# A change to a kernel

A Trainium2 kernel in raw Bass. Each change is traced through the code before it is run; then its result is given, and at the end why.

## The inputs

The reference program's inputs, by name, type and shape:

~~~text
x: float32 [8, 512, 256]
cond_1024: float32 [8, 256]
L0_cond_router_W: float32 [512, 8]
L0_cond_router_bias: float32 [8]
L0_cond_w1: float32 [256, 512]
L0_cond_w3: float32 [256, 512]
L0_cond_w2: float32 [512, 256]
L0_cond_W1e: float32 [8, 256, 256]
L0_cond_W2e: float32 [8, 256, 256]
L1_cond_Wxz: float32 [256, 256]
L1_cond_bxz: float32 [256]
L1_cond_Whz: float32 [256, 256]
L1_cond_bhz: float32 [256]
L1_cond_Wxr: float32 [256, 256]
L1_cond_bxr: float32 [256]
L1_cond_Whr: float32 [256, 256]
L1_cond_bhr: float32 [256]
L1_cond_Wxh: float32 [256, 256]
L1_cond_bxh: float32 [256]
L1_cond_Whh: float32 [256, 256]
L1_cond_bhh: float32 [256]
L1_cond_Whq: float32 [256, 256]
L1_cond_bhq: float32 [256]
~~~

## The kernel

This version passes the check below. Parts that the changes do not touch are left out, as marked.

~~~python
import concourse.bass as bass
from concourse import mybir
from contextlib import ExitStack
def moe_then_gru(nc, x, cond, router_w, router_b, w1, w3, w2, we1, we2,
                 wxz, bxz, whz, bhz, wxr, bxr, whr, bhr, wxh, bxh, whh, bhh, whq, bhq, out):
    F32 = mybir.dt.float32
    F32R = mybir.dt.float32r
    ALU = mybir.AluOpType
    ACT = mybir.ActivationFunctionType
    AX = mybir.AxisListType
    B, T, C = x.shape
    P = 128
    TS = P // B
    NT = T // TS
    KC = C // P
    HS = w1.shape[1]
    NE = we1.shape[0]
    HE = we1.shape[2]
    NSH = HS // P
    NUP = NSH + NE
    NDN = 1 + NE
    HRING = NE // 2
    NG = 4
    GW = C // NG
    Q = 32
    NI = GW // Q
    GATES = 3
    RW = GATES * GW
    TOP_K = 2
    SHARE = 1.0 / (1 + TOP_K)
    HALF = TS // 2
    ctx = ExitStack()
    with ctx:
        def sb(name, shape, dtype=F32):
            return ctx.enter_context(nc.sbuf_tensor(name, shape, dtype))
        def sem(name):
            return ctx.enter_context(nc.semaphore(name))
        x_all = sb("x_all", [P, NT, C])
        xT_all = sb("xT_all", [P, NT, KC, P])
        cond_tok = sb("cond_tok", [P, C])
        condT = sb("condT", [P, KC, P])
# ... lines 42 to 48 left out
        gru_raw = sb("gru_raw", [P, 11, KC, C])
        raw = [gru_raw[:, r, :, :] for r in range(7)]
        ordered = {r: gru_raw[:, 7 + i, :, :] for i, r in enumerate((1, 3, 5, 6))}
        we2_raw = gru_raw[:, 0:NE, :, :]
        we2_high = sb("we2_high", [P, NE, HE // P, C], F32R)
        we2_low = sb("we2_low", [P, NE, HE // P, C], F32R)
        wxT = sb("wxT", [P, KC, NG, GATES, GW])
        whT = sb("whT", [P, GATES, NI, C])
        wqT = sb("wqT", [P, NI, C])
        bias_x = sb("bias_x", [P, NG, GATES, GW])
        bias_h = sb("bias_h", [P, NG, GATES, GW])
        bias_q = sb("bias_q", [P, C])
        ident = sb("ident", [P, P])
# ... lines 62 to 85 left out
        x1T = sb("x1T", [P, KC, P])
        spent = gru_raw[:, :, :, :].rearrange("p r o c -> p (r o c)")
        xs = spent[:, 0:TS * RW].rearrange("p (t c) -> p t c", t=TS)
        spent = spent[:, TS * RW:]
        xproj = spent[:, 0:NG * RW].rearrange("p (j c) -> p j c", j=NG)
        spent = spent[:, NG * RW:]
        x_res, y_bias, y_out = (spent[:, i * C:(i + 1) * C] for i in range(3))
        yst = spent[:, 3 * C:3 * C + NI * P].rearrange("p (i t) -> p i t", i=NI)
        h0_rows = sb("h0_rows", [P, NI, Q])
        t_r = sb("t_r", [P, NI, Q])
        t_z = sb("t_z", [P, NI, Q])
        t_h = sb("t_h", [P, NI, Q])
        t_rT = sb("t_rT", [P, NI, Q])
        t_zT = sb("t_zT", [P, NI, Q])
        rhT = sb("rhT", [P, NI, B])
        h0T = sb("h0T", [P, NI, Q])
        factors = sb("factors", [P, NI, B, 2])
        terms = sb("terms", [P, NI, Q, 2])
        hist = sb("hist", [P, TS, NI, B, 2])
        bank = [ctx.enter_context(nc.psum_tensor(f"bank{i}", [P, 512], F32)) for i in range(8)]
        r_ps, zc_ps = bank[0], bank[1]
        up_ps = bank[2:5]
        dn_ps = bank[5:7]
        misc = bank[7]
        tr_ps = bank[0:4]
        lg_ps = bank[4:6]
        by_token = nc.dram_tensor("gate_inputs_by_token", [P, NG, RW], F32, kind="Internal").ap()
        ld_x = [sem(f"ld_x{h}") for h in range(2)]
        ld_router = sem("ld_router")
        ld_gru = sem("ld_gru")
        ld_bias = sem("ld_bias")
        ld_w13 = sem("ld_w13")
        ld_w2 = sem("ld_w2")
        ld_we1 = sem("ld_we1")
        ld_we2 = [sem(f"ld_we2_{part}") for part in range(3)]
        ident0 = sem("ident0")
        ident_ready = sem("ident_ready")
        consts_ready = sem("consts_ready")
        ordered_done = sem("ordered_done")
        tr_done = sem("tr_done")
        tr_act = sem("tr_act")
        tr_dve = sem("tr_dve")
        rw_zeroed = sem("rw_zeroed")
        rw_ready = sem("rw_ready")
        lg_done = sem("lg_done")
        lgT_ready = sem("lgT_ready")
        logits_done = sem("logits_done")
        logits_ready = sem("logits_ready")
        score_ready = sem("score_ready")
        gates_ready = sem("gates_ready")
        dve_setup = sem("dve_setup")
        bias_ready = sem("bias_ready")
        xT_loaded = sem("xT_loaded")
        xg_loaded = sem("xg_loaded")
        up_done = sem("up_done")
        sig_done = sem("sig_done")
        silu_done = sem("silu_done")
        shared_ready = sem("shared_ready")
        gelu_ready = sem("gelu_ready")
        dn_done = sem("dn_done")
        acc_done = sem("acc_done")
# ... lines 147 to 154 left out
        bits_set = sem("bits_set")
        we2_high_ready = sem("we2_high_ready")
        we2_split = sem("we2_split")
        xs_zeroed = sem("xs_zeroed")
        low_ready = sem("low_ready")
        seeded_r = sem("seeded_r")
        seeded_zc = sem("seeded_zc")
        hT_ready = sem("hT_ready")
        r_done = sem("r_done")
        z_done = sem("z_done")
        c_done = sem("c_done")
        tr_ready = sem("tr_ready")
        tz_ready = sem("tz_ready")
        th_ready = sem("th_ready")
        trT_done = sem("trT_done")
        tzT_done = sem("tzT_done")
        a_ready = sem("a_ready")
        thT_done = sem("thT_done")
        rhT_ready = sem("rhT_ready")
        yst_ready = sem("yst_ready")
        y_done = sem("y_done")
        kept_busy = sem("kept_busy")
        x_res_loaded = sem("x_res_loaded")
        y_bias_done = sem("y_bias_done")
        y_ready = sem("y_ready")
        out_stored = sem("out_stored")
        XG = NT * KC // 4
        TG = NT // (2 * NG)
        WORDER = [(0, "x", 0), (2, "x", 1), (4, "x", 2), (1, "h", 0), (3, "h", 1), (5, "h", 2), (6, "q", 0)]
        WSCALE = {"x": [1.0, 1.0, 1.0], "h": [1.0, 1.0, 0.5], "q": [1.0]}
        WGROUPS = [(r, kind, gate, k) for r, kind, gate in WORDER for k in range(KC)]
        NTR = XG + 1 + len(WGROUPS)
        LG_AFTER = XG + GATES * KC
        gru_w = [wxr, whr, wxz, whz, wxh, whh, whq]
        gate_bx = [bxr, bxz, bxh]
        gate_bh = [bhr, bhz, bhh]
        LDX, LDR, LDG = 16 * B, 16 * (2 + B), 16 * (7 + NG)
        LDB = 16 * (2 * GATES * 1 + 1)
        def evacuate(m):
            src = tr_ps[m % 4]
            if m < XG:
                n = 4 // KC
                return xT_all[:, m * n:(m + 1) * n, :, :].rearrange("p n k t -> p (n k t)"), src[:, 0:512], 1.0
            if m == XG:
                return condT[:, :, :].rearrange("p k t -> p (k t)"), src[:, 0:C], 1.0
            _, kind, gate, k = WGROUPS[m - XG - 1]
            s = WSCALE[kind][gate]
            if kind == "x":
                return wxT[:, k, :, gate, :], src[:, 0:C].rearrange("p (j n) -> p j n", j=NG), s
            if kind == "h":
                return whT[:, gate, k, :], src[:, 0:C], s
            return wqT[:, k, :], src[:, 0:C], s
        lgT = [a[:, :, :].rearrange("p u t -> p (u t)") for a in (hid, hid_full)]
        XP_STEP = 2
        Y_STEP = XP_STEP + KC * GATES
        OUT_STEP = 12
        UNITS = [~0, 0, ~1, 1, ~2, 2, ~3, 3] + list(range(NSH, NE))
        UP_MM = 2 * KC
        UP_COUNT1 = [1, 1, 0, 0, 0, 0, 0, 0, 0, 0, 0, 0, 0, 0, 1, 0]
        UP_COUNT2 = [4, 4, 4, 4, 3, 2, 2, 2, 2, 2, 2, 4, 4, 4, 2, 0]
        SHARED = NE
        GROUPS = [0, 1, 2, SHARED] + list(range(3, NE))
        HB = HE // P
        PARTS = [(k, part) for k in range(HB) for part in ("high high", "high low")] + [(k, "low high") for k in range(HB)]
        DN_MM = [(g, k, part) for g, e in enumerate(GROUPS)
                 for k, part in ([(k, "whole") for k in range(NSH)] if e == SHARED else PARTS)]
        DN_COUNT1 = [0, 0, 0, 0, 0, 0, 0, 0, 0, 0, 1, 1, 5, 5, 2, 4]
        DN_COUNT2 = [0, 0, 0, 0, 2, 4, 4, 4, 4, 1, 1, 0, 0, 0, 4, 8]
        def plan(counts1, counts2):
            gap1, gap2, placed = [], [], 0
            for count1, count2 in zip(counts1, counts2):
                gap1.append(range(placed, placed + count1))
                gap2.append(range(placed + count1, placed + count1 + count2))
                placed += count1 + count2
            return gap1, gap2, placed
        UP_GAP1, UP_GAP2, placed = plan(UP_COUNT1, UP_COUNT2)
        assert placed == NUP * UP_MM
        DN_GAP1, DN_GAP2, placed = plan(DN_COUNT1, DN_COUNT2)
        DN_REST = range(placed, len(DN_MM))
        ACT_GAP1 = {2: [1], 4: [3], 7: [5], 11: [7], 12: [8], 13: [9], 14: [10]}
        ACT_GAP2 = {0: [0], 2: [2], 4: [4], 8: [6], 14: [11]}
        SILU_GAP1 = {1: [(0, 0)], 3: [(1, 0)], 5: [(2, 0)], 9: [(3, 0)]}
        SILU_GAP2 = {1: [(0, 1)], 3: [(1, 1)], 5: [(2, 1)], 9: [(3, 1)]}
        LOW_GAP1 = {15: 7}
        LOW_GAP2 = {2: 0, 4: 1, 7: 2, 11: 3, 12: 4, 13: 5, 14: 6}
        ADD_GAP2 = {6: 0, 8: 1, 10: 2, 11: 3, 13: 4, 14: 5, 15: 6}
        WE2_PARTS = [slice(0, 3), slice(3, 7), slice(7, NE)]
        EARLY = 4
        SPLIT_STEP = 3
        def stages(n):
            return 0 <= n < NT, n + 2 < NT, 0 <= n + 1 < NT, 0 <= n - 1 < NT
        def iterations(eng, body):
            for n in (-2, -1, 0, 1):
                body(n, *stages(n), n + 3 < NT)
            with eng.Fori(2, NT - 3) as i:
                body(i, True, True, True, True, True)
            for n in range(NT - 3, NT + 1):
                body(n, *stages(n), n + 3 < NT)
        def dn_bank(g):
            return misc if g == NDN - 1 else dn_ps[g % 2]
        def above(n, least):
            return n >= least if isinstance(n, int) else True
        block = ctx.enter_context(nc.Block())
        @block.sync
        def _(sp):
            for h in range(2):
                for b in range(B):
                    sp.dma_start(x_all[b * TS:(b + 1) * TS, h * NT // 2:(h + 1) * NT // 2, :],
                                 x[b, h * T // 2:(h + 1) * T // 2, :].rearrange("(n t) c -> t n c", t=TS)).then_inc(ld_x[h], 16)
            sp.dma_start(rw_sb[:, :, :], router_w.rearrange("(k p) e -> p k e", p=P)).then_inc(ld_router, 16)
            sp.dma_start(rbias[:, :], router_b.rearrange("(a e) -> a e", a=1).to_broadcast([P, NE])).then_inc(ld_router, 16)
            for b in range(B):
                sp.dma_start(cond_tok[b * TS:(b + 1) * TS, :],
                             cond[b:b + 1, :].to_broadcast([TS, C])).then_inc(ld_router, 16)
            for r in range(7):
                sp.dma_start(raw[r][:, :, :], gru_w[r].rearrange("(o p) c -> p o c", p=P)).then_inc(ld_gru, 16)
            sp.wait_ge(consts_ready, 1)
            for j in range(NG):
                sp.dma_start(h0_rows[Q * j:Q * j + B, :, :], cond[:, GW * j:GW * (j + 1)].rearrange("b (i q) -> b i q", i=NI)).then_inc(ld_gru, 16)
            sp.wait_ge(tr_act, 1)
            sp.dma_start(xT_cur[:, :, :], xT_all[:, 0, :, :]).then_inc(xT_loaded, 16)
            sp.dma_start(w1_sb[:, :, :], w1.rearrange("(k p) h -> p k h", p=P)).then_inc(ld_w13, 16)
            sp.dma_start(w3_sb[:, :, :], w3.rearrange("(k p) h -> p k h", p=P)).then_inc(ld_w13, 16)
            sp.dma_start(we1_sb[:, :, :, :], we1.rearrange("e (k p) h -> p e k h", p=P)).then_inc(ld_we1, 16)
            sp.wait_ge(ordered_done, len(ordered) * KC)
            sp.wait_ge(tr_done, LG_AFTER + 1)
            for part, experts in enumerate(WE2_PARTS):
                if experts.stop > len(raw):
                    sp.wait_ge(tr_done, NTR)
                sp.dma_start(we2_raw[:, experts, :, :], we2[experts].rearrange("e (k p) c -> p e k c", p=P)).then_inc(ld_we2[part], 16)
            for gate in range(GATES):
                for dst, src in ((bias_x, gate_bx[gate]), (bias_h, gate_bh[gate])):
                    sp.dma_start(dst[:, :, gate, :], src.rearrange("(a j n) -> a j n", a=1, j=NG)
                                 .to_broadcast([P, NG, GW])).then_inc(ld_bias, 16)
            sp.dma_start(bias_q[:, :], bhq.rearrange("(a c) -> a c", a=1).to_broadcast([P, C])).then_inc(ld_bias, 16)
            sp.dma_start(w2_sb[:, :, :], w2.rearrange("(k p) c -> p k c", p=P)).then_inc(ld_w2, 16)
            def gate_rows(half, done):
                for j in range(NG):
                    src = by_token[:, j, :].rearrange("(b t) c -> b t c", b=B)[:, half * HALF:(half + 1) * HALF, :]
                    sp.dma_start(xs[Q * j:Q * j + B, half * HALF:(half + 1) * HALF, :], src).then_inc(done, 16)
            def body(n, scan, moe, proj, outs, more):
                if moe:
                    if above(n, -1):
                        sp.wait_ge(acc_done, NDN * (n + 2))
                    sp.dma_start(x_cur[:, :], x_all[:, bass.ds(n + 2, 1), :].rearrange("p a c -> p (a c)")).then_inc(xg_loaded, 16)
                    sp.wait_ge(gates_ready, 2 if above(n, EARLY - 2) else 1)
                    sp.dma_start(gates_cur[:, :], gates_all[:, bass.ds(n + 2, 1), :].rearrange("p a c -> p (a c)")).then_inc(xg_loaded, 16)
                if proj:
                    sp.wait_ge(acc_done, NDN * (n + 2))
                    sp.dma_start(x_all[:, bass.ds(n + 1, 1), :].rearrange("p a c -> p (a c)"), x1_cur[:, :]).then_inc(x1_stored, 16)
                if outs:
                    if above(n, 2):
                        sp.wait_ge(y_ready, n - 1)
                    if not proj:
                        sp.wait_ge(x1_stored, 16 * n)
                    sp.dma_start(x_res[:, :], x_all[:, bass.ds(n - 1, 1), :].rearrange("p a c -> p (a c)")).then_inc(x_res_loaded, 16)
                if proj:
                    sp.wait_ge(xp_ready, GATES * (n + 2))
                    sp.dma_start(by_token, xproj[:, :, :]).then_inc(xp_stored, 16)
                    sp.wait_ge(xp_stored, 16 * (n + 2))
# ... lines 315 to 320 left out
                if more:
                    sp.wait_ge(up_done, NUP * (n + 3))
                    sp.dma_start(xT_cur[:, :, :], xT_all[:, bass.ds(n + 3, 1), :, :].rearrange("p a k t -> p (a k) t")).then_inc(xT_loaded, 16)
                if proj:
                    if scan:
                        sp.wait_ge(seeded_zc, TS * (n + 1))
                    gate_rows(1, xs_second)
            def out_tile(n):
                return out[:, bass.ds(n * TS, TS), :]
            iterations(sp, body)
            sp.wait_ge(out_stored, 16 * NT)
        @block.gpsimd
        def _(pool):
            pool.memset(h0_rows[:, :, :], 0.0).then_inc(ident0, 1)
            pool.memset(ident[:, :], 0.0).then_inc(ident0, 1)
            pool.wait_ge(ident0, 2)
            pool.affine_select(out=ident[:, :], in_=ident[:, :], compare_op=ALU.not_equal, fill=1.0, base=0,
                               pattern=[[-1, P]], channel_multiplier=1).then_inc(ident_ready, 1)
            for e in range(NE):
                pool.memset(rank[:, e:e + 1], float(NE - e)).then_inc(ident0, 1)
            pool.memset(zeros[:, :], 0.0).then_inc(ident0, 1)
            pool.memset(factors[:, :, :, :], 0.0).then_inc(ident0, 1)
            pool.wait_ge(ident0, 2 + NE + 2)
            pool.drain().then_inc(consts_ready, 1)
            pool.wait_ge(ld_gru, LDG)
            for r, w in ordered.items():
                for o in range(KC):
                    pool.tensor_copy(w[:, o, :].rearrange("p (i j c) -> p i j c", i=NI, j=NG),
                                     raw[r][:, o, :].rearrange("p (j i c) -> p i j c", j=NG, i=NI)).then_inc(ordered_done, 1)
            pool.wait_ge(we2_split, NE)
            pool.memset(xs, 0.0).then_inc(xs_zeroed, 1)
        @block.scalar
        def _(act):
            for m in range(0, NTR, 2):
                act.wait_ge(tr_done, m + 1)
                dst, src, s = evacuate(m)
                act.activation(dst, src, ACT.Copy, scale=s).then_inc(tr_act, 1)
                if m == XG:
                    act.wait_ge(lg_done, 1)
                    act.activation(lgT[0], lg_ps[0][:, :], ACT.Copy).then_inc(lgT_ready, 1)
                if m == LG_AFTER:
                    act.wait_ge(logits_ready, 1)
                    act.activation(score[:, :, :], logits[:, :, :], ACT.Sigmoid).then_inc(score_ready, 1)
            def consume_up(n, place):
                u, ps = UNITS[place], up_ps[place % len(up_ps)]
                act.wait_ge(up_done, NUP * (n + 2) + place + 1)
                if u < 0:
                    act.activation(sig[:, ~u, :], ps[:, 0:P], ACT.Tanh, scale=0.5).then_inc(sig_done, 1)
                else:
                    if u >= 2 or above(n, -1):
                        act.wait_ge(low_ready, NE * (n + 2) + u - 1)
                    act.activation(hid_full[:, u % 2, :], ps[:, 0:2 * P], ACT.Gelu)
                    act.activation(hid_high[:, u % HRING, :], ps[:, 0:2 * P], ACT.Gelu).then_inc(gelu_ready, 1)
            def seed(n, s, ps, cols, used, done):
                if isinstance(n, int) and n == 0 and s == 0:
                    act.wait_ge(bits_set, 2)
                else:
                    act.wait_ge(used, NI * (TS * n + s))
                act.activation(ps[:, 0:cols.stop - cols.start], xs[:, s, cols], ACT.Copy).then_inc(done, 1)
            def seed_r(n, s):
                seed(n, s, r_ps, slice(0, GW), tr_ready, seeded_r)
            def seed_zc(n, s):
                seed(n, s, zc_ps, slice(GW, RW), th_ready, seeded_zc)
            def body(n, scan, moe, proj, outs, more):
                for s in range(TS):
                    after = (n, s + 1) if s + 1 < TS and scan else (n + 1, 0) if s + 1 == TS and proj else None
                    if scan:
                        act.wait_ge(r_done, TS * n + s + 1)
                        for i in range(NI):
                            act.activation(t_r[:, i, :], r_ps[:, i * Q:(i + 1) * Q], ACT.Tanh, scale=0.5).then_inc(tr_ready, 1)
                    if scan:
                        act.wait_ge(z_done, TS * n + s + 1)
                        act.activation(t_z[:, :, :].rearrange("p i q -> p (i q)"), zc_ps[:, 0:GW], ACT.Tanh, scale=0.5).then_inc(tz_ready, 1)
                    if after:
                        seed_r(*after)
# ... lines 396 to 404 left out
                    if scan:
                        act.wait_ge(c_done, TS * n + s + 1)
                        for i in range(NI):
                            act.activation(t_h[:, i, :], zc_ps[:, GW + i * Q:GW + (i + 1) * Q], ACT.Tanh, scale=-1.0).then_inc(th_ready, 1)
                    if scan and s == HALF - 2:
                        act.wait_ge(xs_second, 16 * NG * (n + 1))
                    if proj and s == TS - 2:
                        act.wait_ge(xs_first, 16 * NG * (n + 2))
                    if after:
                        seed_zc(*after)
                    if moe:
                        for u in ACT_GAP2.get(s, []):
                            consume_up(n, u)
                    if isinstance(n, int) and n == -2 and 0 <= s - SPLIT_STEP < NE:
                        e = s - SPLIT_STEP
                        for part, experts in enumerate(WE2_PARTS):
                            if e == experts.start:
                                act.wait_ge(ld_we2[part], 16)
                        act.activation(we2_high[:, e, :, :], we2_raw[:, e, :, :], ACT.Copy).then_inc(we2_high_ready, 1)
                    if proj and s == XP_STEP - 1:
                        act.wait_ge(x1T_done, n + 2)
                        act.activation(x1T[:, :, :].rearrange("p k t -> p (k t)"), misc[:, 0:C], ACT.Copy)\
                           .then_inc(x1T_ready, 1)
            iterations(act, body)
        @block.vector
        def _(dve):
            chain = [0]
            def link(ins):
                chain[0] += 1
                ins.then_inc(dve_setup, 1)
                dve.wait_ge(dve_setup, chain[0])
            dve.memset(rw_wide[:, :, :], 0.0).then_inc(rw_zeroed, 1)
            def over_tiles(a, tiles):
                return a.rearrange("p (a e) -> p a e", a=1).to_broadcast([P, tiles.stop - tiles.start, NE])
            def over_experts(a):
                return a.rearrange("p (n a) -> p n a", a=1).to_broadcast([P, a.shape[-1], NE])
            for m in range(1, NTR, 2):
                dve.wait_ge(tr_done, m + 1)
                dst, src, s = evacuate(m)
                dve.tensor_scalar(dst, src, s, None, ALU.mult).then_inc(tr_dve, 1)
                if m == XG - 1:
                    dve.wait_ge(ld_router, LDR)
                    dve.wait_ge(rw_zeroed, 1)
                    for k in range(KC):
                        dve.tensor_copy(rw_wide[:, k, 0:NE], rw_sb[:, k, :]).then_inc(rw_ready, 1)
                    dve.wait_ge(lg_done, 2)
                    dve.tensor_copy(lgT[1], lg_ps[1][:, :]).then_inc(lgT_ready, 1)
                if m == LG_AFTER - 1:
                    dve.wait_ge(logits_done, 1)
                    link(dve.tensor_copy(rbase[:, :], misc[:, NT * NE:(NT + 1) * NE]))
                    dve.tensor_tensor(logits[:, :, :], misc[:, 0:NT * NE].rearrange("p (n e) -> p n e", e=NE),
                                      over_tiles(rbase[:, :], slice(0, NT)), ALU.add).then_inc(logits_ready, 1)
            dve.wait_ge(ld_gru, LDG)
            link(dve.transpose(h0T[:, :, :].rearrange("p i q -> p (i q)"), h0_rows[:, :, :].rearrange("p i q -> p (i q)")))
            for i in range(NI):
                dve.tensor_copy(hist[:, TS - 1, i, :, 1], h0T[:, i, 0:B]).then_inc(hT_ready, 1)
            def score_tiles(tiles):
                dve.wait_ge(consts_ready, 1)
                dve.wait_ge(score_ready, 1)
                link(dve.tensor_tensor(sel[:, tiles, :], score[:, tiles, :], over_tiles(rbias[:, :], tiles), ALU.add))
            def find_best(tiles):
                link(dve.tensor_reduce(best[:, tiles], sel[:, tiles, :], AX.X, ALU.max))
                link(dve.tensor_tensor(hit[:, tiles, :], sel[:, tiles, :], over_experts(best[:, tiles]), ALU.is_equal))
                link(dve.tensor_tensor(hit[:, tiles, :], hit[:, tiles, :], over_tiles(rank[:, :], tiles), ALU.mult))
            def choose(k, tiles):
                link(dve.tensor_reduce(best[:, tiles], hit[:, tiles, :], AX.X, ALU.max))
                link(dve.tensor_tensor(first[:, tiles, :], hit[:, tiles, :], over_experts(best[:, tiles]), ALU.is_equal))
                if k == 0:
                    link(dve.tensor_copy(mask[:, tiles, :], first[:, tiles, :]))
                    link(dve.scalar_tensor_tensor(sel[:, tiles, :], first[:, tiles, :], -1e30, sel[:, tiles, :], ALU.mult, ALU.add))
                else:
                    link(dve.tensor_tensor(mask[:, tiles, :], mask[:, tiles, :], first[:, tiles, :], ALU.add))
            def sum_chosen(tiles):
                link(dve.tensor_tensor(score[:, tiles, :], score[:, tiles, :], mask[:, tiles, :], ALU.mult))
                link(dve.tensor_reduce(den[:, tiles], score[:, tiles, :], AX.X, ALU.add))
                link(dve.tensor_scalar(okay[:, tiles], den[:, tiles], 1e-9, None, ALU.is_gt))
                link(dve.tensor_scalar(rden[:, tiles], den[:, tiles], 1e-9, None, ALU.add))
                link(dve.reciprocal(rden[:, tiles], rden[:, tiles]))
                link(dve.scalar_tensor_tensor(rden[:, tiles], rden[:, tiles], SHARE, okay[:, tiles], ALU.mult, ALU.mult))
                link(dve.tensor_scalar(okay[:, tiles], okay[:, tiles], -SHARE / TOP_K, SHARE / TOP_K, ALU.mult, ALU.add))
            def make_gates(tiles):
                link(dve.tensor_tensor(score[:, tiles, :], score[:, tiles, :], over_experts(rden[:, tiles]), ALU.mult))
                link(dve.tensor_tensor(mask[:, tiles, :], mask[:, tiles, :], over_experts(okay[:, tiles]), ALU.mult))
                dve.tensor_tensor(gates_all[:, tiles, :], score[:, tiles, :], mask[:, tiles, :], ALU.add).then_inc(gates_ready, 1)
# ... lines 489 to 495 left out
            def gate_biases():
                dve.wait_ge(ld_bias, LDB)
                dve.tensor_tensor(bias_x[:, :, :, :], bias_x[:, :, :, :], bias_h[:, :, :, :], ALU.add).then_inc(bias_ready, 1)
            late = slice(EARLY, NT)
            SETUP = {(-2, 15): gate_biases, (-1, 0): lambda: score_tiles(late),
# ... lines 501 to 503 left out
            def shared_hidden(n, u, second, scan):
                ps = up_ps[UNITS.index(~u) % len(up_ps)]
                if not second:
                    dve.wait_ge(sig_done, NSH * (n + 2) + u + 1)
                    dve.scalar_tensor_tensor(sig[:, u, :], sig[:, u, :], 1.0, ps[:, 0:P], ALU.add, ALU.mult)\
                       .then_inc(silu_done, 1)
                else:
                    if not scan:
                        dve.wait_ge(silu_done, NSH * (n + 2) + u + 1)
                    dve.tensor_tensor(hid[:, u, :], sig[:, u, :], ps[:, P:2 * P], ALU.mult).then_inc(shared_ready, 1)
            def split_low(n, e):
                dve.wait_ge(gelu_ready, NE * (n + 2) + e + 1)
                dve.tensor_tensor(hid_low[:, e % HRING, :], hid_full[:, e % 2, :],
                                  hid_high[:, e % HRING, :].bitcast(F32), ALU.subtract).then_inc(low_ready, 1)
# ... lines 518 to 530 left out
            def add_bias(n, q):
                dve.wait_ge(xp_done, GATES * (n + 1) + q + 1)
                if isinstance(n, int) and n == -1:
                    dve.wait_ge(bias_ready, 1)
                else:
                    dve.wait_ge(xp_stored, 16 * (n + 1))
                    dve.wait_ge(xs_second, 16 * NG * (n + 1))
                    if q == GATES - 1:
                        dve.wait_ge(seeded_zc, TS * n + HALF)
                cols = slice(q * C, (q + 1) * C)
# ... lines 541 to 544 left out
            def finish_out(n):
                dve.wait_ge(y_done, n)
                if above(n, 2):
                    dve.wait_ge(y_ready, n - 1)
                dve.tensor_tensor(y_bias[:, :], misc[:, 0:C], bias_q[:, :], ALU.add).then_inc(y_bias_done, 1)
            def add_x1(n):
                dve.wait_ge(y_bias_done, n)
                dve.wait_ge(x_res_loaded, 16 * n)
                if above(n, 2):
                    dve.wait_ge(out_stored, 16 * (n - 1))
                dve.tensor_tensor(y_out[:, :], y_bias[:, :], x_res[:, :], ALU.add).then_inc(y_ready, 1)
# ... lines 556 to 593 left out
                    if proj and s >= XP_STEP and (s - XP_STEP) % 2 == 1 and s < Y_STEP:
                        add_bias(n, (s - XP_STEP) // 2)
                    if moe:
                        for u, second in SILU_GAP2.get(s, []):
                            shared_hidden(n, u, second, scan)
                    if outs and s == Y_STEP + NI - 1:
                        finish_out(n)
                    if outs and s == OUT_STEP:
                        add_x1(n)
                    if moe and s in LOW_GAP2:
                        split_low(n, LOW_GAP2[s])
                    if moe and s in ADD_GAP2:
                        accumulate(n, ADD_GAP2[s], scan)
                    if isinstance(n, int) and (n, s) in SETUP:
                        SETUP[n, s]()
                    if isinstance(n, int) and n == -2:
                        e = s - SPLIT_STEP
                        if 0 <= e < NE:
                            dve.wait_ge(we2_high_ready, e + 1)
                            dve.tensor_tensor(we2_low[:, e, :, :], we2_raw[:, e, :, :], we2_high[:, e, :, :].bitcast(F32), ALU.subtract)\
                               .then_inc(we2_split, 1)
            iterations(dve, body)
        @block.tensor
        def _(pe):
            pe.wait_ge(ident_ready, 1)
            pe.wait_ge(consts_ready, 1)
            def transposes(m):
                if m >= 4:
                    pe.wait_ge(tr_act if m % 2 == 0 else tr_dve, (m - 4) // 2 + 1)
                dst = tr_ps[m % 4]
                if m < XG:
                    blocks = [x_all[:, (4 * m + i) // KC, ((4 * m + i) % KC) * P:((4 * m + i) % KC + 1) * P] for i in range(4)]
                elif m == XG:
                    blocks = [cond_tok[:, k * P:(k + 1) * P] for k in range(KC)]
                else:
                    r, kind, gate, k = WGROUPS[m - XG - 1]
                    blocks = [(raw[r] if kind == "x" else ordered[r])[:, o, k * P:(k + 1) * P] for o in range(KC)]
                for i, blk in enumerate(blocks):
                    last = pe.transpose(dst[:, i * P:(i + 1) * P], blk, ident[:, :])
                last.then_inc(tr_done, 1)
            for h in range(2):
                pe.wait_ge(ld_x[h], LDX)
                for m in range(h * XG // 2, (h + 1) * XG // 2):
                    transposes(m)
            pe.wait_ge(ld_router, LDR)
            transposes(XG)
            pe.wait_ge(rw_ready, KC)
            pe.wait_ge(tr_act, XG // 2 + 1)
            pe.wait_ge(tr_dve, XG // 2)
            for h in range(2):
                for k in range(KC):
                    for j in range(NG):
                        first_tile = (h * NG + j) * TG
                        last = pe.matmul(lg_ps[h][Q * j:Q * (j + 1), :], rw_wide[:, k, :],
                                         xT_all[:, first_tile:first_tile + TG, k, :],
                                         start=(k == 0), stop=(k == KC - 1), tile_position=(0, Q * j), skip_group_check=True)
                last.then_inc(lg_done, 1)
            pe.wait_ge(ld_gru, LDG)
            for m in range(XG + 1, LG_AFTER + 1):
                transposes(m)
            for k in range(KC):
                pe.matmul(misc[:, NT * NE:(NT + 1) * NE], condT[:, k, :], rw_sb[:, KC + k, :], start=(k == 0), stop=(k == KC - 1))
            for h in range(2):
                pe.wait_ge(lgT_ready, h + 1)
                for i in range(TG):
                    last = pe.matmul(misc[:, 0:NT * NE].rearrange("p (h j i e) -> p h i j e", h=2, j=NG, i=TG)[:, h, i, :, :],
                                     lgT[h][:, i * P:(i + 1) * P],
                                     ident[:, :].rearrange("p (j q) -> p j q", j=NG)[:, :, 0:NE], start=True, stop=True)
            last.then_inc(logits_done, 1)
            pe.wait_ge(ordered_done, len(ordered) * KC)
            for m in range(LG_AFTER + 1, NTR):
                transposes(m)
            pe.wait_ge(tr_act, (NTR + 1) // 2)
            pe.wait_ge(tr_dve, NTR // 2)
            for p in (r_ps, zc_ps):
                pe.matmul(p[:, 0:2 * GW], zeros[:, :], zeros[:, 0:2 * GW], start=True, stop=True).then_inc(bits_set, 1)
            def up(n, m):
                place, half, k = m // UP_MM, m % UP_MM // KC, m % KC
                u, ring = UNITS[place], len(up_ps)
                if m % UP_MM == 0:
                    if place == 0:
                        pe.wait_ge(xT_loaded, 16 * (n + 3))
                        if isinstance(n, int) and n == -2:
                            pe.wait_ge(ld_w13, 32)
                            pe.wait_ge(ld_we1, 16)
                    if place >= ring:
                        before = UNITS[place - ring]
                        if before < 0:
                            pe.wait_ge(shared_ready, NSH * (n + 2) + ~before + 1)
                        else:
                            pe.wait_ge(gelu_ready, NE * (n + 2) + before + 1)
                    elif above(n, -1):
                        pe.wait_ge(gelu_ready, NE * (n + 1) + UNITS[place - ring] + 1)
                if u < 0:
                    w = (w1_sb, w3_sb)[half][:, k, ~u * P:(~u + 1) * P]
                else:
                    w = we1_sb[:, u, k, half * P:(half + 1) * P]
                last = pe.matmul(up_ps[place % ring][:, half * P:(half + 1) * P], w, xT_cur[:, k, :],
                                 start=(k == 0), stop=(k == KC - 1))
                if m % UP_MM == UP_MM - 1:
                    last.then_inc(up_done, 1)
            def down(n, m):
                g, k, part = DN_MM[m]
                e, ps = GROUPS[g], dn_bank(g)
                first = m == 0 or DN_MM[m - 1][0] != g
                last = m + 1 == len(DN_MM) or DN_MM[m + 1][0] != g
                if first:
                    if g == 0 and above(n, -1):
# ... lines 702 to 722 left out
            def free_misc(n, proj, outs):
                if outs:
                    pe.wait_ge(y_bias_done, n)
                elif proj:
                    pe.wait_ge(xp_ready, GATES * (n + 2))
                else:
                    pe.wait_ge(logits_ready, 1)
            def transpose_x1(n):
                pe.wait_ge(acc_done, NDN * (n + 2))
                for k in range(KC):
                    last = pe.transpose(misc[:, k * P:(k + 1) * P], x1_cur[:, k * P:(k + 1) * P], ident[:, :])
                last.then_inc(x1T_done, 1)
            def project(n, q, k):
                if k == 0:
                    if q == 0:
                        pe.wait_ge(x1T_ready, n + 2)
                    if q > 0 or above(n, 0):
                        pe.wait_ge(xp_ready, GATES * (n + 1) + q)
                last = pe.matmul(misc[:, 0:C], x1T[:, k, :],
                                 wxT[:, k, :, :, :].rearrange("p j g c -> p (j g c)")[:, q * C:(q + 1) * C],
                                 start=(k == 0), stop=(k == KC - 1))
                if k == KC - 1:
                    last.then_inc(xp_done, 1)
            def output(n, i, proj):
                if i == 0:
                    pe.wait_ge(yst_ready, n)
                    if proj:
                        pe.wait_ge(xp_ready, GATES * (n + 2))
                    else:
                        pe.wait_ge(y_bias_done, n - 1)
                last = pe.matmul(misc[:, 0:C], yst[:, i, :], wqT[:, i, :], start=(i == 0), stop=(i == NI - 1))
                if i == NI - 1:
                    last.then_inc(y_done, 1)
            def gate_product(ps, col, gate, lhsT, i):
                for j in reversed(range(NG)):
                    last = pe.matmul(ps[Q * j:Q * j + B, col:col + GW], lhsT[:, i, :],
                                     whT[:, gate, i, j * GW:(j + 1) * GW], start=False, stop=(i == NI - 1),
                                     tile_position=(0, Q * j), skip_group_check=True)
                return last
            def keep_busy(count):
                for _ in range(count):
                    pe.matmul(up_ps[0][:, 0:2 * P], zeros[:, :], w1_sb[:, 0, 0:2 * P], start=True, stop=True).then_inc(kept_busy, 1)
            def body(n, scan, moe, proj, outs, more):
                for s in range(TS):
# ... lines 767 to 788 left out
                    if moe:
                        for m in UP_GAP1[s]:
                            up(n, m)
                        for m in DN_GAP1[s]:
                            down(n, m)
                    elif scan and not (proj and XP_STEP - 1 <= s < Y_STEP or Y_STEP <= s < Y_STEP + NI):
                        keep_busy(1)
                    if scan:
                        for i in range(NI):
                            pe.wait_ge(rhT_ready, g + i + 1)
                            if i == 0:
                                pe.wait_ge(tz_ready, TS * n + s + 1)
                            last = gate_product(zc_ps, GW, 2, rhT, i)
                        last.then_inc(c_done, 1)
                    if moe:
                        for m in UP_GAP2[s]:
                            up(n, m)
                        for m in DN_GAP2[s]:
                            if DN_MM[m] == (NDN - 1, *PARTS[0]):
                                free_misc(n, proj, outs)
                            down(n, m)
                    elif scan:
                        keep_busy(2)
            iterations(pe, body)
_INS = ['x', 'cond_1024', 'L0_cond_router_W', 'L0_cond_router_bias', 'L0_cond_w1', 'L0_cond_w3', 'L0_cond_w2',
# ... lines 814 to 816 left out
def kernel(**inputs):
    import numpy as np
    import concourse.bacc as bacc
    from concourse.bass_utils import run_bass_kernel_spmd
    nc = bacc.Bacc("TRN2", target_bir_lowering=False, num_devices=1)
    arrays, args = {}, []
    for name in _INS:
        a = np.ascontiguousarray(inputs[name])
        arrays[f"in_{name}"] = a
        args.append(nc.dram_tensor(f"in_{name}", a.shape, mybir.dt.from_np(a.dtype), kind="ExternalInput").ap())
    args.append(nc.dram_tensor("out_0", arrays["in_x"].shape, mybir.dt.float32, kind="ExternalOutput").ap())
    moe_then_gru(nc, *args)
    r = run_bass_kernel_spmd(nc, [arrays], core_ids=[0])
    return r.results[0]["out_0"]
~~~

## The check

Each version is built for the chip and then run in the instruction-level simulator with its race detector on. The run must end, and the outputs must be finite and agree with the reference within bounds. A version can fail by a data race, a semaphore race, a deadlock, NaN or inf, wrong values, a read of memory that it has not written, or a refusal by the build. The simulator fills memory that was never written with NaN and refuses most reads of bytes that still belong to an earlier tile. The race detector takes semaphore waits and drains, with what follows from them, as order. Queue order serves between TensorE's matmuls and transposes, except in the row-tile case below; on another engine it does not order a compute instruction's write after an earlier compute instruction's read, whatever the distance. It also counts as data races, when nothing orders them, two engines on one PSUM bank and 32-partition quadrant, reads included; two matmuls from different row tiles of one tiling mode into one bank and quadrant; and two Pool instructions in which different Q7 cores both read or both write the same 16 partitions, the cores being counted from each operand's start partition. A wait on an engine's compute instruction covers its earlier compute instructions. Most reads of SBUF or PSUM bytes last written under another tensor's name are refused, padding included.

## Change 1, to the kernel above

~~~diff
--- before.py
+++ after.py
@@ -113,6 +113,7 @@
         ld_x = [sem(f"ld_x{h}") for h in range(2)]
         ld_router = sem("ld_router")
         ld_gru = sem("ld_gru")
+        ld_h0 = sem("ld_h0")
         ld_bias = sem("ld_bias")
         ld_w13 = sem("ld_w13")
         ld_w2 = sem("ld_w2")
@@ -182,22 +183,27 @@
         TG = NT // (2 * NG)
         WORDER = [(0, "x", 0), (2, "x", 1), (4, "x", 2), (1, "h", 0), (3, "h", 1), (5, "h", 2), (6, "q", 0)]
         WSCALE = {"x": [1.0, 1.0, 1.0], "h": [1.0, 1.0, 0.5], "q": [1.0]}
-        WGROUPS = [(r, kind, gate, k) for r, kind, gate in WORDER for k in range(KC)]
-        NTR = XG + 1 + len(WGROUPS)
-        LG_AFTER = XG + GATES * KC
+        W_X, W_REST = ([(kind, r, gate, k) for r, kind, gate in WORDER if (kind == "x") == is_x for k in range(KC)]
+                       for is_x in (True, False))
+        X_HALVES = [[("tokens", i) for i in range(h * XG // 2, (h + 1) * XG // 2)] for h in range(2)]
+        TR = X_HALVES[0] + W_X + X_HALVES[1] + [("cond",)] + W_REST
+        NTR = len(TR)
+        W_X_END = XG // 2 + len(W_X)
+        LG_FROM = TR.index(("cond",))
+        LG_AFTER = LG_FROM + 4
         gru_w = [wxr, whr, wxz, whz, wxh, whh, whq]
         gate_bx = [bxr, bxz, bxh]
         gate_bh = [bhr, bhz, bhh]
-        LDX, LDR, LDG = 16 * B, 16 * (2 + B), 16 * (7 + NG)
-        LDB = 16 * (2 * GATES * 1 + 1)
+        LDX, LDR, LDG, LDH, LDB = 16 * B, 16 * (2 + B), 16 * len(gru_w), 16 * NG, 16 * (2 * GATES + 1)
         def evacuate(m):
             src = tr_ps[m % 4]
-            if m < XG:
-                n = 4 // KC
-                return xT_all[:, m * n:(m + 1) * n, :, :].rearrange("p n k t -> p (n k t)"), src[:, 0:512], 1.0
-            if m == XG:
+            kind = TR[m][0]
+            if kind == "tokens":
+                i, n = TR[m][1], 4 // KC
+                return xT_all[:, i * n:(i + 1) * n, :, :].rearrange("p n k t -> p (n k t)"), src[:, 0:512], 1.0
+            if kind == "cond":
                 return condT[:, :, :].rearrange("p k t -> p (k t)"), src[:, 0:C], 1.0
-            _, kind, gate, k = WGROUPS[m - XG - 1]
+            _, _, gate, k = TR[m]
             s = WSCALE[kind][gate]
             if kind == "x":
                 return wxT[:, k, :, gate, :], src[:, 0:C].rearrange("p (j n) -> p j n", j=NG), s
@@ -257,27 +263,30 @@
         block = ctx.enter_context(nc.Block())
         @block.sync
         def _(sp):
-            for h in range(2):
+            def load_x(h):
                 for b in range(B):
                     sp.dma_start(x_all[b * TS:(b + 1) * TS, h * NT // 2:(h + 1) * NT // 2, :],
                                  x[b, h * T // 2:(h + 1) * T // 2, :].rearrange("(n t) c -> t n c", t=TS)).then_inc(ld_x[h], 16)
+            load_x(0)
+            for r in range(7):
+                sp.dma_start(raw[r][:, :, :], gru_w[r].rearrange("(o p) c -> p o c", p=P)).then_inc(ld_gru, 16)
+            load_x(1)
             sp.dma_start(rw_sb[:, :, :], router_w.rearrange("(k p) e -> p k e", p=P)).then_inc(ld_router, 16)
             sp.dma_start(rbias[:, :], router_b.rearrange("(a e) -> a e", a=1).to_broadcast([P, NE])).then_inc(ld_router, 16)
             for b in range(B):
                 sp.dma_start(cond_tok[b * TS:(b + 1) * TS, :],
                              cond[b:b + 1, :].to_broadcast([TS, C])).then_inc(ld_router, 16)
-            for r in range(7):
-                sp.dma_start(raw[r][:, :, :], gru_w[r].rearrange("(o p) c -> p o c", p=P)).then_inc(ld_gru, 16)
             sp.wait_ge(consts_ready, 1)
             for j in range(NG):
-                sp.dma_start(h0_rows[Q * j:Q * j + B, :, :], cond[:, GW * j:GW * (j + 1)].rearrange("b (i q) -> b i q", i=NI)).then_inc(ld_gru, 16)
+                sp.dma_start(h0_rows[Q * j:Q * j + B, :, :],
+                             cond[:, GW * j:GW * (j + 1)].rearrange("b (i q) -> b i q", i=NI)).then_inc(ld_h0, 16)
             sp.wait_ge(tr_act, 1)
             sp.dma_start(xT_cur[:, :, :], xT_all[:, 0, :, :]).then_inc(xT_loaded, 16)
             sp.dma_start(w1_sb[:, :, :], w1.rearrange("(k p) h -> p k h", p=P)).then_inc(ld_w13, 16)
             sp.dma_start(w3_sb[:, :, :], w3.rearrange("(k p) h -> p k h", p=P)).then_inc(ld_w13, 16)
             sp.dma_start(we1_sb[:, :, :, :], we1.rearrange("e (k p) h -> p e k h", p=P)).then_inc(ld_we1, 16)
             sp.wait_ge(ordered_done, len(ordered) * KC)
-            sp.wait_ge(tr_done, LG_AFTER + 1)
+            sp.wait_ge(tr_done, W_X_END)
             for part, experts in enumerate(WE2_PARTS):
                 if experts.stop > len(raw):
                     sp.wait_ge(tr_done, NTR)
@@ -355,7 +364,7 @@
                 act.wait_ge(tr_done, m + 1)
                 dst, src, s = evacuate(m)
                 act.activation(dst, src, ACT.Copy, scale=s).then_inc(tr_act, 1)
-                if m == XG:
+                if m == LG_FROM:
                     act.wait_ge(lg_done, 1)
                     act.activation(lgT[0], lg_ps[0][:, :], ACT.Copy).then_inc(lgT_ready, 1)
                 if m == LG_AFTER:
@@ -442,7 +451,7 @@
                 dve.wait_ge(tr_done, m + 1)
                 dst, src, s = evacuate(m)
                 dve.tensor_scalar(dst, src, s, None, ALU.mult).then_inc(tr_dve, 1)
-                if m == XG - 1:
+                if m == LG_FROM - 1:
                     dve.wait_ge(ld_router, LDR)
                     dve.wait_ge(rw_zeroed, 1)
                     for k in range(KC):
@@ -454,7 +463,7 @@
                     link(dve.tensor_copy(rbase[:, :], misc[:, NT * NE:(NT + 1) * NE]))
                     dve.tensor_tensor(logits[:, :, :], misc[:, 0:NT * NE].rearrange("p (n e) -> p n e", e=NE),
                                       over_tiles(rbase[:, :], slice(0, NT)), ALU.add).then_inc(logits_ready, 1)
-            dve.wait_ge(ld_gru, LDG)
+            dve.wait_ge(ld_h0, LDH)
             link(dve.transpose(h0T[:, :, :].rearrange("p i q -> p (i q)"), h0_rows[:, :, :].rearrange("p i q -> p (i q)")))
             for i in range(NI):
                 dve.tensor_copy(hist[:, TS - 1, i, :, 1], h0T[:, i, 0:B]).then_inc(hT_ready, 1)
@@ -621,25 +630,30 @@
                 if m >= 4:
                     pe.wait_ge(tr_act if m % 2 == 0 else tr_dve, (m - 4) // 2 + 1)
                 dst = tr_ps[m % 4]
-                if m < XG:
-                    blocks = [x_all[:, (4 * m + i) // KC, ((4 * m + i) % KC) * P:((4 * m + i) % KC + 1) * P] for i in range(4)]
-                elif m == XG:
+                kind = TR[m][0]
+                if kind == "tokens":
+                    blocks = [x_all[:, b // KC, b % KC * P:(b % KC + 1) * P] for b in range(4 * TR[m][1], 4 * TR[m][1] + 4)]
+                elif kind == "cond":
                     blocks = [cond_tok[:, k * P:(k + 1) * P] for k in range(KC)]
                 else:
-                    r, kind, gate, k = WGROUPS[m - XG - 1]
+                    _, r, _, k = TR[m]
                     blocks = [(raw[r] if kind == "x" else ordered[r])[:, o, k * P:(k + 1) * P] for o in range(KC)]
                 for i, blk in enumerate(blocks):
                     last = pe.transpose(dst[:, i * P:(i + 1) * P], blk, ident[:, :])
                 last.then_inc(tr_done, 1)
-            for h in range(2):
-                pe.wait_ge(ld_x[h], LDX)
-                for m in range(h * XG // 2, (h + 1) * XG // 2):
-                    transposes(m)
-            pe.wait_ge(ld_router, LDR)
-            transposes(XG)
+            for m in range(LG_FROM + 1):
+                if TR[m] == X_HALVES[0][0]:
+                    pe.wait_ge(ld_x[0], LDX)
+                elif TR[m] == W_X[0]:
+                    pe.wait_ge(ld_gru, LDG)
+                elif TR[m] == X_HALVES[1][0]:
+                    pe.wait_ge(ld_x[1], LDX)
+                elif TR[m] == ("cond",):
+                    pe.wait_ge(ld_router, LDR)
+                transposes(m)
             pe.wait_ge(rw_ready, KC)
-            pe.wait_ge(tr_act, XG // 2 + 1)
-            pe.wait_ge(tr_dve, XG // 2)
+            pe.wait_ge(tr_act, LG_FROM // 2 + 1)
+            pe.wait_ge(tr_dve, (LG_FROM + 1) // 2)
             for h in range(2):
                 for k in range(KC):
                     for j in range(NG):
@@ -648,8 +662,8 @@
                                          xT_all[:, first_tile:first_tile + TG, k, :],
                                          start=(k == 0), stop=(k == KC - 1), tile_position=(0, Q * j), skip_group_check=True)
                 last.then_inc(lg_done, 1)
-            pe.wait_ge(ld_gru, LDG)
-            for m in range(XG + 1, LG_AFTER + 1):
+            pe.wait_ge(ordered_done, len(ordered) * KC)
+            for m in range(LG_FROM + 1, LG_AFTER + 1):
                 transposes(m)
             for k in range(KC):
                 pe.matmul(misc[:, NT * NE:(NT + 1) * NE], condT[:, k, :], rw_sb[:, KC + k, :], start=(k == 0), stop=(k == KC - 1))
@@ -660,7 +674,6 @@
                                      lgT[h][:, i * P:(i + 1) * P],
                                      ident[:, :].rearrange("p (j q) -> p j q", j=NG)[:, :, 0:NE], start=True, stop=True)
             last.then_inc(logits_done, 1)
-            pe.wait_ge(ordered_done, len(ordered) * KC)
             for m in range(LG_AFTER + 1, NTR):
                 transposes(m)
             pe.wait_ge(tr_act, (NTR + 1) // 2)
~~~

### Trace

1. The hunks in order.
 - a: a new semaphore `ld_h0`.
 - b: `WGROUPS` is replaced by `W_X`, `W_REST` and one list `TR`; `LG_FROM`, `W_X_END` and a new `LG_AFTER` appear; `LDG` loses the h0 loads and `LDH` appears; `evacuate` reads `TR`.
 - c: SP loads the first half of x, then the seven GRU weights, then the second half; the h0 loads increment `ld_h0`; the wait before the we2 loads becomes `W_X_END`.
 - d: ACT starts its logits copy at `m == LG_FROM`.
 - e: DVE makes `rw_wide` and its logits copy at `m == LG_FROM - 1`.
 - f: DVE waits on `ld_h0` before its h0 transpose.
 - g: PE runs one transpose loop to `LG_FROM`, with changed `tr_act` and `tr_dve` counts.
 - h: the `ordered_done` wait moves before the second transpose batch, which is now `LG_FROM + 1 .. LG_AFTER`.
 - i: the old `ordered_done` wait is removed.

2. Sizes. `UP_COUNT1` sums to 3 and `UP_COUNT2` to 45, so `NUP * UP_MM` is 48. With NSH = 4 from `UNITS`, this fits NE = 8 and KC = 2, so C = 256, GW = 64, NI = 2. The step lists give TS = 16 and B = 8. `lgT` copies a whole 512-column bank made from TG blocks of 128, so TG = 4, NT = 32, XG = 16. Before: NTR = 31, LG_AFTER = 22. After: `TR` holds 8 + 6 + 8 + 1 + 8 = 31 entries, W_X_END = 14, LG_FROM = 22, LG_AFTER = 26.

3. Does each entry reach the right destination? Entries are `(kind, r, gate, k)`. `evacuate` takes `_, _, gate, k` and `transposes` takes `_, r, _, k`. m = 0 is tokens 0 into `xT_all[:, 0:2]`; m = 8 is ("x", 0, 0, 0) into `wxT[:, 0, :, 0, :]`; m = 14 is tokens 8 into tiles 16 and 17; m = 22 is cond; m = 30 is ("q", 6, 0, 1) into `wqT[:, 1]`. Token blocks 4i..4i+3 match i's two tiles. Closed.

4. Parity. Even m goes to ACT and odd m to DVE. LG_FROM = 22 and LG_AFTER = 26 are even, while 21 and 25 are odd, so every `if m ==` branch is reached.

5. Do the first 23 transposes run? At m = 8 PE waits `ld_gru` 112, and seven DMAs give 7 * 16 = 112. At m = 14 it waits for the second x half, and at m = 22 for `ld_router`. SP issues all of these before its wait on `consts_ready`, and Pool signals that before its own `ld_gru` wait. No cycle. A bank is reused after `(m - 4) // 2 + 1` evacuations: m = 4 needs one ACT evacuation, and m = 22 needs 10, which is through m = 18. Good.

6. Is `xT_all` complete at the router matmuls? PE waits `tr_act` 22 // 2 + 1 = 12, which is even m 0..22, and `tr_dve` 23 // 2 = 11, which is odd m 1..21. All tokens and `condT` are covered. `rw_ready` 2 comes from DVE after m = 21, which needs `ld_router` and DVE's own `rw_zeroed`. Closed.

7. May the we2 loads overwrite raw weights early? They fill slots 0..7 of `gru_raw`. Slots 0, 2 and 4 are read by m = 8..13, and `tr_done` 14 covers them. Slots 1, 3, 5 and 6 are read by Pool only, and `ordered_done` 8 covers them. Slot 7 is `ordered[1]`, and the part 7:8 has stop 8 > 7, so it waits `tr_done` 31. Closed.

8. h0. Four loads give `ld_h0` 64 = LDH. They follow `consts_ready`, which follows Pool's memset and drain, so the padding rows are written under the same name and ordered through the DMA to DVE. Pool's `ld_gru` wait needs only the raw weights. Closed.

9. The second batch is m = 23..26. The moved `ordered_done` wait covers `ordered[1]` and `ordered[3]`; Pool's copies depend only on `ld_gru`. The bank waits are: m = 23 `tr_dve` 10, m = 24 `tr_act` 11, m = 25 `tr_dve` 11, m = 26 `tr_act` 12. These evacuations are done at m = 19, 20, 21 and 22. No deadlock and no bank conflict in banks 0..3.

10. After that batch PE runs `pe.wait_ge(lgT_ready, h + 1)`. Who increments `lgT_ready`? ACT does with `lgT[0]`, after its m = 22 evacuation and `lg_done` 1. DVE does with `lgT[1]`, after m = 21 and `lg_done` 2. These are two engines with no wait between them. The h = 0 wait for 1 is meant for ACT, since the matmuls that follow read `lgT[0]`. Can DVE's increment meet it? Nothing makes DVE wait for ACT: `lg_done` 2 comes from PE, and PE waits on nothing from ACT between h = 0 and h = 1.

11. Is the wait closed by earlier waits on PE, as it was before? In the old code the batch was m = 17..22. There m = 21 waited `tr_dve` 9, the evacuation of m = 17, which DVE issues after `lgT[1]`; and m = 22 waited `tr_act` 10, the evacuation of m = 18, which ACT issues after `lgT[0]`. A wait on an engine's compute instruction covers its earlier compute instructions, so both increments were already in when PE reached `lgT_ready`. The six transposes carried that order.

12. Now the batch has four. The highest waits are `tr_act` 12 (m = 22) and `tr_dve` 11 (m = 21), both issued before the logits copies on their engines. `tr_act` 13 would be needed to cover `lgT[0]`, and the first to ask for it is m = 28, later. `condT` adds no wait, and `ordered_done` is Pool's. So the h = 0 wait can be met by either engine's increment, and if DVE's comes first, PE reads `lgT[0]` while ACT is still writing it. The Trainium skill's overview says that engines run in parallel and synchronize only through semaphores, so a usually earlier ACT copy is no order.

13. The rest. After `lgT_ready` 2, both copies are done. DVE at m = 25 waits `logits_done`; ACT at m = 26 evacuates first, then waits `logits_ready`. m = 30 needs `tr_act` 14, which is m = 26, so the tail runs. The final counts 16 and 15 match 31 groups. `misc` is next gated by the printed `free_misc`, unchanged.

14. Weighing. Indices, buffer reuse, h0 and we2 close. One fault remains: `lgT_ready` has two unordered incrementers, and PE's wait for 1 no longer follows both. The usual timing favours ACT, so values would likely be right, but the wait is ambiguous on the happens-before order. The forecast is a semaphore race at the h = 0 wait, with the data race on `lgT[0]` as its consequence.

Verdict before the run: it fails with a semaphore race (chance of passing: 10 in 100).

### Result

The version failed with a semaphore race.

~~~text
SemaphoreRace: DVE (I-1981) increments semaphore 122:lgT_ready from 1 to 2 and is not ordered after PE (I-5007)'s wait for it >= 1, which can be met by Activation (I-371) (incremented it to 1) and also by this update: on hardware the wait may pass after either.
~~~

## Trying a fix

Steps 10 to 12 found it: semaphore 122, `lgT_ready`, is raised by DVE I-1981 and Activation I-371 without order, so PE I-5007's wait for 1 is ambiguous. A semaphore per copy names the producer of each `lgT[h]` and keeps the four-transpose batch.

~~~diff
--- before.py
+++ after.py
@@ -130,5 +130,5 @@
         rw_ready = sem("rw_ready")
         lg_done = sem("lg_done")
-        lgT_ready = sem("lgT_ready")
+        lgT_ready = [sem(f"lgT_ready{h}") for h in range(2)]
         logits_done = sem("logits_done")
         logits_ready = sem("logits_ready")
@@ -367,5 +367,5 @@
                 if m == LG_FROM:
                     act.wait_ge(lg_done, 1)
-                    act.activation(lgT[0], lg_ps[0][:, :], ACT.Copy).then_inc(lgT_ready, 1)
+                    act.activation(lgT[0], lg_ps[0][:, :], ACT.Copy).then_inc(lgT_ready[0], 1)
                 if m == LG_AFTER:
                     act.wait_ge(logits_ready, 1)
@@ -458,5 +458,5 @@
                         dve.tensor_copy(rw_wide[:, k, 0:NE], rw_sb[:, k, :]).then_inc(rw_ready, 1)
                     dve.wait_ge(lg_done, 2)
-                    dve.tensor_copy(lgT[1], lg_ps[1][:, :]).then_inc(lgT_ready, 1)
+                    dve.tensor_copy(lgT[1], lg_ps[1][:, :]).then_inc(lgT_ready[1], 1)
                 if m == LG_AFTER - 1:
                     dve.wait_ge(logits_done, 1)
@@ -669,5 +669,5 @@
                 pe.matmul(misc[:, NT * NE:(NT + 1) * NE], condT[:, k, :], rw_sb[:, KC + k, :], start=(k == 0), stop=(k == KC - 1))
             for h in range(2):
-                pe.wait_ge(lgT_ready, h + 1)
+                pe.wait_ge(lgT_ready[h], 1)
                 for i in range(TG):
                     last = pe.matmul(misc[:, 0:NT * NE].rearrange("p (h j i e) -> p h i j e", h=2, j=NG, i=TG)[:, h, i, :, :],
~~~

Each semaphore now has one incrementer and one wait for 1, so PE reads `lgT[0]` only after ACT's copy and `lgT[1]` only after DVE's. Neither copy depends on the later matmuls, so no cycle arises. The cost is one more semaphore. A left-out use of `lgT_ready` or another fault hidden behind the first remains possible, but the printed bank, count and load waits close. Chance of passing: 90 in 100.

The patched version passed the check.

The run confirms that the split semaphore passes with four transposes in the batch; nothing was run on a chip. The patch cures the fault: each wait names its producer, and the two copies stay unordered against each other. It keeps the overlap in which the h = 0 matmuls may start before DVE's copy ends, and costs one more semaphore. The printed lines show no other place to mend. The pass tests the hunks together, so no single hunk is proven alone.

## Why change 1 failed

The rule that decides the case is the message's: a wait for at least 1 that two unordered increments can meet says nothing of which copy is done. When increments brought in by earlier waits do not already meet a wait for at least 1, an increment that the wait did not count is safe only if it is ordered after the wait or after the counted increment. DVE's was ordered after neither.

Before the change, the waits at m = 21 and m = 22 had brought in both increments.

On a chip the wrong read is possible, though it was not run: by the Trainium skill's overview, engines synchronize only through semaphores, so DVE's increment could release PE while `lgT[0]` is unwritten.

The trace in hindsight. The forecast was right. Steps 10 to 12 decided it, and their counts hold: `tr_dve` 9 and `tr_act` 10 before, `tr_act` 12 and `tr_dve` 11 after, and `tr_act` 13 first asked for at m = 28. The message bears out step 12 on the h = 0 wait and shows that ACT incremented first in that run, as step 14 expected. The pass of the patched version agrees with the closings of steps 5 to 9. The wrong read of `lgT[0]` that step 12 describes was not seen in a run.

To carry over. When a change shortens or reorders a batch of instructions, recount which earlier waits that batch carried, and check each wait below the full count of a semaphore whose increments are not ordered against each other, as when two engines raise it.
